# A change to a kernel

A Trainium2 kernel in raw Bass. Each change is traced through the code before it is run; then its result is given, and at the end why.

## The inputs

The reference program's inputs, by name, type and shape:

~~~text
x: float32 [32, 100, 256]
ctx_1024: float32 [32, 361, 256]
L0_xattn_Wq: float32 [256, 256]
L0_xattn_bq: float32 [256]
L0_xattn_Wk: float32 [256, 256]
L0_xattn_bk: float32 [256]
L0_xattn_Wv: float32 [256, 256]
L0_xattn_bv: float32 [256]
L0_xattn_gamma: float32 [256]
L0_xattn_beta: float32 [256]
L0_ffn_ln_g: float32 [256]
L0_ffn_ln_b: float32 [256]
L0_ffn_rW: float32 [256, 8]
L0_ffn_rb: float32 [8]
L0_ffn_W1: float32 [8, 256, 512]
L0_ffn_b1: float32 [8, 512]
L0_ffn_W2: float32 [8, 512, 256]
L0_ffn_b2: float32 [8, 256]
~~~

## The kernel

This version passes the check below. Parts that the changes do not touch are left out, as marked.

~~~python
import concourse.bass as bass
from concourse import mybir
from contextlib import ExitStack
FP32 = mybir.dt.float32
BF16 = mybir.dt.bfloat16
I32 = mybir.dt.int32
U32 = mybir.dt.uint32
ALU = mybir.AluOpType
ACT = mybir.ActivationFunctionType
AXIS = mybir.AxisListType
B, Q, D = 32, 100, 256
KEYS = 361
H, DH = 16, 16
E, HF = 8, 512
# ... lines 15 to 26 left out
X_LOADS = [slice(0, FIRST), slice(FIRST, 12), slice(12, 22), slice(22, B)]
X_PER = {-1: 0, 0: 10, 1: 10}
TAIL_FROM = B - 2
X_PARTS = [slice(0, FIRST), slice(FIRST, 12), slice(12, B)]
SCORES_LAG, GUARD_LAG, VALUES_LAG = 3, 6, 9
QPAD = 128
NT = (2 * B * Q + E * 127) // 128
ROW = D + 2
CH = 16
EARLY = 24
GROUPS = [slice(0, EARLY), slice(EARLY, B)]
# ... lines 38 to 70 left out
def moment(turn, i, s):
    return lambda name: isinstance(turn, int) and EARLY_PLACE[name] == i * NG + s
# ... lines 73 to 80 left out
    before = [o for o in others if o[0] < at(name, here)]
# ... lines 82 to 85 left out
def pipeline(eng, iteration, first=1, last=9):
    for i in range(-3, 3 * first):
        iteration(0, i)
    with eng.Fori(first, last) as turn:
        for r in range(3):
            iteration(turn, r)
    for i in range(3 * last, 36):
        iteration(0, i)
def build(nc, x, ctx_t, wq_t, bq, wk_t, bk, wv_t, bv, gamma, beta, ln_g, ln_b, rw, rb, w1, b1, w2, b2,
          ident_d, route_c, sum_c, zscr, zf_d, odd_d, out):
    es = ExitStack()
    with es:
        def sem(name):
            return es.enter_context(nc.semaphore(name))
# ... lines 100 to 108 left out
        lnb_c = sb(es, "lnb_c", [128, 2])
        b1_s = sb(es, "b1_s", [128, E, 4])
        route_const, rw_scaled, shift_done, rb_shifted, b1_loaded, b1_shift, b1_shifted = (sem(k) for k in (
            "route_const", "rw_scaled", "shift_done", "rb_shifted", "b1_loaded", "b1_shift", "b1_shifted"))
        rb_s = sb(es, "rb_s", [Q, E])
        w1_s = sb(es, "w1_s", [128, 2, E, HF])
# ... lines 115 to 121 left out
        w1_loaded = sem("w1_loaded")
# ... lines 123 to 161 left out
        route_step, exp_ready, picks_ready, sums_done = (sem(k) for k in ("route_step", "exp_ready", "picks_ready", "sums_done"))
# ... lines 163 to 199 left out
        def gates(dve, group):
# ... lines 201 to 221 left out
        def local_places(dve, bank, group, before):
            v, part = nc.vector, GROUPS[group]
            wide = [Q, 2, part.stop - part.start, E]
# ... lines 225 to 234 left out
        with att:
# ... lines 236 to 284 left out
            pj = [pb(att, f"pj{k}", [128, 512]) for k in range(2)]
# ... lines 286 to 320 left out
            def _(sp):
# ... lines 322 to 332 left out
                pad_keys(slice(0, 1), stacks_padded)
# ... lines 334 to 337 left out
                def later_loads():
                    pad_keys(slice(1, 3), others_padded)
                    for dst, src in zip(row_c, (gamma, beta)):
                        sp.dma_start(dst[:], src.unsqueeze(0).broadcast_to([Q, D])).then_inc(tail_const, 16)
                def iteration(turn, i):
                    if isinstance(turn, int) and i == -1:
                        later_loads()
                    for s in range(NG):
                        early = moment(turn, i, s)
# ... lines 347 to 352 left out
                        for d in due(turn, i, s, -1, "SP", "zin"):
                            sp.wait_ge(z_stored[d.slot], 16 * d.turn + 16)
                            rows = zscr[d.slot].rearrange("h q w -> (h q w)").rearrange("(r n) -> r n", n=D)
                            sp.dma_start(z_in[:, d.slot], rows).then_inc(z_loaded[d.slot], 16)
                        for m in due(turn, i, s, 1, "SP", "max"):
                            sp.wait_ge(m_copied, m.index + 1)
                            sp.dma_start(q_stack[MROW:MROW + 3, m.slot, :, 0:Q], m_part[:]).then_inc(m_stacked[m.slot], 16)
                        for d in due(turn, i, s, -1, "SP", "zout"):
                            sp.wait_ge(z_step, Z_STEPS * d.index + Z_STEPS)
                            sp.dma_start(zscr[d.slot].rearrange("h q w -> q h w"), zn[:]).then_inc(z_stored[d.slot], 16)
                        for w in due(turn, i, s, 3, "SP", "q"):
                            sp.wait_ge(q_low_ready, w.index + 1)
                            after(sp, s_t_done, NG * w.index - NG * 2)
                            for g, p in enumerate(QPART):
                                sp.dma_start(q_stack[g:ROWS:len(PROD), w.slot].rearrange("r h k -> r (h k)"),
                                             q_part[:, w.slot, p].rearrange("p t k -> p (t k)")).then_inc(q_stacked[w.slot], 16)
                        for w in due(turn, i, s, 3, "SP", "k"):
                            sp.wait_ge(k_low_ready, w.index + 1)
                            after(sp, s_t_done, NG * w.index - NG * 2)
                            for g, p in enumerate(PROD):
                                sp.dma_start(k_stack[g:ROWS:len(PROD), w.slot].rearrange("r h k -> r (h k)"),
                                             k_part[:, w.slot, p].rearrange("p t k -> p (t k)")).then_inc(k_stacked[w.slot], 16)
                        for f in due(turn, i, s, -3, "SP", "zf"):
                            sp.wait_ge(zf_ready, f.index + 1)
                            sp.dma_start(zf_d[f.index, :, 0:D], zf_s[:, f.slot]).then_inc(zf_stored[f.slot], 16)
                            sp.wait_ge(x2_step, f.index + 1)
                            sp.dma_start(out[f.index], x_all[:, f.index]).then_inc(x2_stored, 16)
                        if early("store"):
                            store_gates(sp, 0)
                    if isinstance(turn, int) and i == 30:
                        sp.wait_ge(k_low_ready, B)
                        sp.dma_start(cst, route_c).then_inc(cst_loaded, 16)
                        sp.dma_start(sums, sum_c).then_inc(cst_loaded, 16)
                pipeline(sp, iteration, last=9)
                for k in range(3):
                    sp.wait_ge(zf_stored[k], 16 * len(range(k, B, 3)))
            @blk.gpsimd
            def _(pool):
                nc.gpsimd.memset(pad_rows[:], 1.0).then_inc(rows_written, 1)
                pool.wait_ge(rows_written, 1)
                nc.gpsimd.memset(pad_rows[0:MROW - ROWS], 0.0).then_inc(rows_written, 1)
                for n, (dst, fill) in enumerate(((half[:], -0.5), (unit[:], 1.0), (v_aug[:, :, :, DH:32], 0.0), (v_aug[:, :, :, DH:DH + 1], 1.0))):
                    nc.gpsimd.memset(dst, fill).then_inc(memsets, 1)
                    pool.wait_ge(memsets, n + 1)
                g = nc.gpsimd
                def inverse_deviation_x(k):
                    pool.wait_ge(ln0_step, 8 * (k + 1))
                    g.tensor_tensor(rstd0[:, X_PARTS[k]], ln0[0][:, X_PARTS[k]], half[:, 0:1].broadcast_to([Q, X_PARTS[k].stop - X_PARTS[k].start]), ALU.pow).then_inc(rstd0_ready, 1)
                inverse_deviation_x(0)
                def iteration(turn, i):
                    if isinstance(turn, int) and i == 2:
                        for k in range(4):
                            pool.wait_ge(x_loaded[k], 16)
                        pool.wait_ge(tail_const, 16 * 2)
                    for s in range(NG):
                        for b in due(turn, i, s, 1, "POOL", "m_low"):
                            pool.wait_ge(m_split, M_STEPS * b.index + 3)
                            g.tensor_tensor(m_low, m_rest[:], m_mid, ALU.subtract).then_inc(m_split, 1)
                        for e in due(turn, i, s, -2, "POOL", "xb"):
                            after(pool, y_step, 2 * e.index)
                            g.tensor_tensor(xb[:], x_all[:, e.index, :], row_c[1][:], ALU.add).then_inc(xbeta_ready, 1)
                        for b in due(turn, i, s, 1, "POOL", "m_rest"):
                            pool.wait_ge(m_split, M_STEPS * b.index + 1)
                            g.tensor_tensor(m_rest[:], negmax[:, b.slot], m_high, ALU.subtract).then_inc(m_split, 1)
                        for a in due(turn, i, s, 3, "POOL", "q_low"):
# ... lines 418 to 456 left out
            def _(pe):
# ... lines 458 to 482 left out
                def project_keys(a, t):
# ... lines 484 to 488 left out
                    for c in range(2):
                        last = nc.tensor.matmul(pj[1][:, 0:KEYS], wk_s[:, c, t * 128:t * 128 + 128],
                                                ct[:, a.slot, c, 0:KEYS], start=(c == 0), stop=(c == 1))
                    last.then_inc(k_done, 1)
                def transpose_rows(a):
# ... lines 494 to 497 left out
                    for c in range(2):
                        last = nc.tensor.transpose(pj[0][:, c * Q:c * Q + Q], drow[:, c * 128:c * 128 + 128], ident[0:Q, 0:Q])
                    last.then_inc(dt_done, 1)
                def project_queries(a):
                    pe.wait_ge(dt_copied, a.index + 1)
                    wait_bank_free(pj_low, "q", a)
                    for t in range(2):
                        for c in range(2):
                            last = nc.tensor.matmul(pj[0][:, t * Q:t * Q + Q], wq_s[:, c, t * 128:t * 128 + 128],
                                                    dt_s[:, c, :], start=(c == 0), stop=(c == 1))
                    last.then_inc(q_done, 1)
                def project_values(b, kt):
# ... lines 510 to 515 left out
                    bank = pj[1 - kt // 2]
                    for c in range(2):
                        last = nc.tensor.matmul(bank[:, kt % 2 * D:kt % 2 * D + D], ct[:, b.slot, c, kt * 128:kt * 128 + 128],
                                                wv_s[:, c, :], start=(c == 0), stop=(c == 1))
                    if kt > 0:
                        last.then_inc((v01_done, v2_done)[kt - 1], 1)
# ... lines 522 to 538 left out
                def scores(b, g):
# ... lines 540 to 543 left out
                    for j in range(4):
                        h = 4 * (g // KT) + j
                        last = nc.tensor.matmul(s_t[g % 2][:, j * Q:j * Q + Q], k_stack[:, b.slot, h, kt * 128:kt * 128 + 128],
                                                q_stack[:, b.slot, h, 0:Q], start=True, stop=True)
                    last.then_inc(s_t_done, 1)
                def values(b, quad):
# ... lines 550 to 553 left out
                    for kt in range(KT):
                        n = LAST if kt == KT - 1 else 128
                        for j in range(4):
                            last = nc.tensor.matmul(zt[32 * j:32 * j + 32, quad * Q:quad * Q + Q], v_aug[0:n, b.slot, kt * H + 4 * quad + j, :],
                                                    p_t[0:n, quad % 2, kt, j * Q:j * Q + Q], start=(kt == 0), stop=(kt == KT - 1))
                    last.then_inc(pv_done, 1)
                def z_rows(d):
                    pe.wait_ge(zt_copied, d.index + 1)
                    wait_bank_free(tr_users, "z", d)
                    for grp in range(G):
                        last = nc.tensor.transpose(tr[0:Q, grp * 128:grp * 128 + 128], zt_s[:, grp * Q:grp * Q + Q], ident[:])
                    last.then_inc(zrow_done, 1)
                def zf_transposed(f):
                    pe.wait_ge(zf_ready, f.index + 1)
                    wait_bank_free(tr_users, "zft", f)
                    for c in range(2):
                        last = nc.tensor.transpose(tr[:, c * Q:c * Q + Q], zf_s[:, f.slot, c * 128:c * 128 + 128], ident[0:Q, 0:Q])
                    last.then_inc(zft_done, 1)
                def router(f):
# ... lines 573 to 576 left out
                    for c in range(2):
                        last = nc.tensor.matmul(tr[0:Q, 256:256 + E], zft[:, c * Q:c * Q + Q], rw_s[:, c, :], start=(c == 0), stop=(c == 1))
                    last.then_inc(logits_done, 1)
                pe.wait_ge(memsets, 4)
                def iteration(turn, i):
                    for s in range(NG):
                        early = moment(turn, i, s)
                        n, g = lagging(turn, i, s, VALUES_LAG)
                        if n.valid() and g % KT == 0:
                            values(n, g // KT)
                        for t in range(2):
                            for a in due(turn, i, s, 3, "PE", f"k{t}"):
                                project_keys(a, t)
                        n, g = lagging(turn, i, s, SCORES_LAG)
                        if n.valid():
                            scores(n, g)
                        for kt in range(3):
                            for b in due(turn, i, s, 1, "PE", f"v{kt}"):
                                project_values(b, kt)
                        for a in due(turn, i, s, 3, "PE", "dt"):
                            transpose_rows(a)
                        for f in due(turn, i, s, -3, "PE", "router"):
                            router(f)
                        b = Batch(turn, i + 1)
                        for h in ROW_SLOTS[s] if b.valid() else ():
                            score_rows(b, h)
                        for d in due(turn, i, s, -1, "PE", "z"):
                            z_rows(d)
                        for f in due(turn, i, s, -3, "PE", "zft"):
                            zf_transposed(f)
                        for a in due(turn, i, s, 3, "PE", "q"):
                            project_queries(a)
                        for b in due(turn, i, s, 1, "PE", "max"):
                            if b.known and b.index == 0:
                                pe.wait_ge(rb_shifted, 1)
                            max_transposed(b)
                        if isinstance(turn, int) and (i, s) == (-2, 6):
                            pe.wait_ge(route_const, 64)
                            for c in range(2):
                                last = nc.tensor.matmul(tr[0:Q, 0:E], lnb_c[:, c:c + 1].broadcast_to([128, Q]), rw_in[:, c], start=(c == 0), stop=(c == 1))
                            last.then_inc(shift_done, 1)
                        if early("sum"):
                            pe.wait_ge(v01_biased, B)
                            sum_choices(pe, pj[1], 0)
                pipeline(pe, iteration)
            @blk.scalar
            def _(act):
                def rows_copied(a):
                    act.wait_ge(dt_done, a.index + 1)
                    after(act, q_done, a.index)
                    nc.scalar.activation(dt_s[:, :, :].rearrange("p c k -> p (c k)"), pj[0][:, 0:2 * Q], ACT.Copy).then_inc(dt_copied, 1)
                def queries_high(a):
                    act.wait_ge(q_done, a.index + 1)
                    after(act, q_stacked[a.slot], STACK_LOADS * a.turn)
                    for t in range(2):
                        nc.scalar.activation(q_part[:, a.slot, 0, t, 0:Q], pj[0][:, t * Q:t * Q + Q], ACT.Identity,
                                             bias=bq_s[:, t:t + 1]).then_inc(qh_ready, 1)
                    after(act, q_low_ready, a.index)
                    for t in range(2):
                        nc.scalar.activation(q_rest[:, t], pj[0][:, t * Q:t * Q + Q], ACT.Identity,
                                             bias=bq_s[:, t:t + 1]).then_inc(q_full_ready, 1)
                def keys_high(a, t):
                    act.wait_ge(k_done, 2 * a.index + 1 + t)
                    if t == 0:
                        after(act, k_stacked[a.slot], STACK_LOADS * a.turn)
                    nc.scalar.activation(k_part[:, a.slot, 0, t, 0:KEYS], pj[1][:, 0:KEYS], ACT.Identity,
                                         bias=bk_s[:, t:t + 1]).then_inc(kh_ready, 1)
                    if t == 0:
                        after(act, k_low_ready, a.index)
                    nc.scalar.activation(k_rest[:, t], pj[1][:, 0:KEYS], ACT.Identity,
                                         bias=bk_s[:, t:t + 1]).then_inc(k_full_ready, 1)
                def queries_middle(a):
# ... lines 649 to 653 left out
                def normalised(b, dst, ready):
                    nc.scalar.activation(dst[:], x_all[:, b.index, :], ACT.Identity, bias=nb0[:, bass.ds(b.index, 1)],
                                         scale=rstd0[:, bass.ds(b.index, 1)]).then_inc(ready, 1)
                def normalise_u(b):
                    act.wait_ge(nb_ready, b.index + 1)
                    after(act, x2_step, b.index)
                    nc.scalar.activation(y[:], u[:], ACT.Identity, bias=nb[:], scale=rstd[:]).then_inc(y_normalised, 1)
                def normalise_y(b):
# ... lines 662 to 665 left out
                    nc.scalar.activation(zf_s[:, b.slot], y[:], ACT.Identity, bias=nb2[:, 1:2], scale=rstd2[:, 1:2]).then_inc(zf_ready, 1)
                    nc.scalar.activation(x_all[:, b.index, :], y[:], ACT.Identity, bias=nb2[:, 0:1], scale=gain[:]).then_inc(x2_step, 1)
# ... lines 668 to 682 left out
                act.dma_start(lnb_c[:], ln_b).then_inc(route_const, 16)
# ... lines 684 to 686 left out
                def iteration(turn, i):
# ... lines 688 to 692 left out
                    if isinstance(turn, int) and 27 <= i < 31:
                        for e in (2 * (i - 27), 2 * (i - 27) + 1):
                            act.dma_start(w1_s[:, :, e, :], w1[e].rearrange("(c p) f -> p c f", p=128)).then_inc(w1_loaded, 16)
                    if isinstance(turn, int) and 31 <= i < 34:
                        last = i - 2
                        act.wait_ge(s_t_done, NG * (last + 1))
                        for e in range(E)[3 * (last % 3):3 * (last % 3) + 3]:
# ... lines 700 to 706 left out
                    for s in range(NG):
                        early = moment(turn, i, s)
# ... lines 709 to 754 left out
                        if early("exp"):
# ... lines 756 to 758 left out
            def _(dve):
# ... lines 760 to 790 left out
                def values_biased(b, last):
                    after(dve, v_ready, b.index)
                    if last:
                        dve.wait_ge(v2_done, b.index + 1)
                        v.tensor_tensor(v_raw[:, 2 * H:3 * H, :].rearrange("p h d -> p (h d)"), pj[0][:, 0:D],
                                        bv_s[:, :], ALU.add).then_inc(v2_biased, 1)
                    else:
                        dve.wait_ge(v01_done, b.index + 1)
                        bias2 = bv_s[:, :].unsqueeze(1).broadcast_to([128, 2, D])
                        v.tensor_tensor(v_raw[:, 0:2 * H, :].rearrange("p (t h) d -> p t (h d)", t=2), pj[1][:, :].rearrange("p (t n) -> p t n", t=2),
# ... lines 801 to 851 left out
                def early_prefix():
# ... lines 853 to 856 left out
                    route(dve, v.tensor_copy(cum[0][:, 16:, :], sum_rows(pj[1], 256, 0)))
# ... lines 858 to 861 left out
                def early_lanes(m):
                    c, half_part = m // 2, slice(m % 2 * EARLY // 2, (m % 2 + 1) * EARLY // 2)
# ... lines 864 to 868 left out
                def iteration(turn, i):
                    for s in range(NG):
                        early = moment(turn, i, s)
                        firsts, seconds = (due(turn, i, s, -2, "DVE", name) for name in ("var", "var2"))
                        for e in firsts:
                            dve.wait_ge(stats_done, 2 * e.index + 1)
                        for e in seconds:
                            dve.wait_ge(stats_done, 2 * e.index + 2)
                        n, g = lagging(turn, i, s, GUARD_LAG)
                        if n.valid() and g % KT == 0:
                            guard(n, g // KT)
                        for b in due(turn, i, s, 1, "DVE", "v"):
                            values_cleaned(b)
                        if isinstance(turn, int) and i == -3 and s == 0:
                            x_variance(0)
                            x_offset(0)
                        if isinstance(turn, int) and i in (-1, 0, 1) and s < X_PER[i]:
                            b0 = 12 + sum(X_PER[j] for j in range(-1, i)) + s
                            for k in (2, 3):
                                if b0 == X_LOADS[k].start:
                                    dve.wait_ge(x_loaded[k], 16)
                            x_sums(range(b0, b0 + 1))
                        if isinstance(turn, int) and (i, s) == (-1, 0):
                            dve.wait_ge(route_const, 64)
                            for c in range(2):
                                v.tensor_scalar(rw_s[:, c], rw_in[:, c], lng_c[:, c:c + 1], None, ALU.mult).then_inc(rw_scaled, 1)
                            dve.wait_ge(shift_done, 1)
                            v.tensor_tensor(rb_s[:], rb_s[:], tr[0:Q, 0:E], ALU.add).then_inc(rb_shifted, 1)
                        if early("ask"):
                            dve.wait_ge(logits_ready, EARLY)
                            ask_exponentials(dve, 0)
                        if early("prob"):
                            probabilities(dve, 0)
                        for c in range(2):
                            if early(f"choose{c}"):
                                choose(dve, 0, c)
                        if early("gates"):
                            gates(dve, 0)
                        if early("prefix"):
                            early_prefix()
                        if early("local"):
                            local_places(dve, pj[1], 0, cum[1][:, 15:15 + EARLY, :])
                        for m in range(4):
                            if early(f"lanes{m}"):
                                early_lanes(m)
                        b = Batch(turn, i + 1)
                        heads_now = ROW_SLOTS[s] if b.valid() else ()
                        for h in heads_now[:1]:
                            row_max(b, h)
                        for e in firsts:
                            aggregate(e, 0)
                        for e in seconds:
                            aggregate(e, 1)
                        for h in heads_now[1:]:
                            row_max(b, h)
                        for e in firsts:
                            variance(e, 0)
                        for e in seconds:
                            variance(e, 1)
                        for d in due(turn, i, s, -1, "DVE", "z"):
                            z_denominator(d)
                            z_reciprocal(d)
                            z_normalised(d)
                        for e in due(turn, i, s, -2, "DVE", "stats"):
                            statistics(e, 0)
                        for e in due(turn, i, s, -2, "DVE", "stats2"):
                            statistics(e, 1)
                        for b in due(turn, i, s, 1, "DVE", "v01"):
# ... lines 937 to 954 left out
        with ffn:
            tile_hot = sb(ffn, "tile_hot", [Q, 4, CH, NT], BF16)
            moved = sb(ffn, "moved", [Q, 2, B, E])
            shift = sb(ffn, "shift", [Q, 2, B])
# ... lines 959 to 963 left out
            lane_late = sb(ffn, "lane_late", [Q, 2, LATE, 128], BF16)
            picked = sb(ffn, "picked", [Q, 4, CH, 2, NT], BF16)
            slot_c = sb(ffn, "slot_c", [128, NT])
            idx_t = [sb(ffn, f"idx_t{k}", [128, NT]) for k in range(2)]
            idx_g = sb(ffn, "idx_g", [128, 4], U32)
            idx_s = sb(ffn, "idx_s", [128, 2], U32)
            zg = sb(ffn, "zg", [128, 4, ROW])
            second = sb(ffn, "second", [128, NT])
            gate = sb(ffn, "gate", [128, 4])
            b1_k = sb(ffn, "b1_k", [128, 2, 4])
            w1_k = sb(ffn, "w1_k", [128, 2, 2, HF])
            zeros = sb(ffn, "zeros", [128, 640])
            zgt = sb(ffn, "zgt", [128, 2, 2 * 128])
            hidt = sb(ffn, "hidt", [128, 2, HF])
            ys = sb(ffn, "ys", [128, 2, D])
            p_zt = pb(ffn, "p_zt", [128, 512])
            p_h = [pb(ffn, f"p_h{k}", [128, 512]) for k in range(2)]
            p_y = [pb(ffn, f"p_y{k}", [128, 512]) for k in range(2)]
            p_r = pb(ffn, "p_r", [128, 512])
            picked_done = sem("picked_done")
            tile_hot_ready, lanes_late, number_ready, query_ready = (sem(k) for k in ("tile_hot_ready", "lanes_late", "number_ready", "query_ready"))
            tiles_known = sem("tiles_known")
            idx_g_ready, idx_s_ready = sem("idx_g_ready"), sem("idx_s_ready")
            gathered = [sem(f"gathered{k}") for k in range(4)]
            scattered = [sem(f"scattered{k}") for k in range(2)]
            zeros_ready, odd_added = sem("zeros_ready"), sem("odd_added")
            zgt_done, zgt_copied, up_done, b1_ready, gelu_done = (sem(k) for k in ("zgt_done", "zgt_copied", "up_done", "b1_ready", "gelu_done"))
            w1_copied = sem("w1_copied")
            gate_ready, y_biased, down_done, y_ready = (sem(k) for k in ("gate_ready", "y_biased", "down_done", "y_ready"))
            blk = ffn.enter_context(nc.Block())
            @blk.sync
            def _(sp):
                sp.dma_start(b1_s[:], b1).then_inc(b1_loaded, 16)
                sp.wait_ge(zeros_ready, 1)
                sp.dma_start(odd_d.rearrange("b q d -> (b q d)").rearrange("(p r n) -> p r n", p=128, n=640),
                             zeros[:].unsqueeze(1).broadcast_to([128, B * Q * D // (128 * 640), 640])).then_inc(odd_zeroed, 16)
                store_gates(sp, 1)
            N_W2 = 16 * (E + 1)
            def tiles(eng, step):
                for k in range(4):
                    step(Tile(0, k))
                with eng.Fori(1, (NT - 9) // 4) as turn:
                    for r in range(4):
                        step(Tile(turn, r))
                for k in range(NT - 9, NT):
                    step(Tile(0, k))
            @blk.tensor
            def _(pe):
                def shift_biases(experts):
                    for e in experts:
                        for j in range(4):
                            for c in range(2):
                                last = nc.tensor.matmul(p_y[1][:, 4 * e + j:4 * e + j + 1], w1_s[:, c, e, j * 128:j * 128 + 128],
                                                        lnb_c[:, c:c + 1], start=(c == 0), stop=(c == 1))
                    last.then_inc(b1_shift, 1)
                pe.wait_ge(w1_loaded, 16 * E)
                shift_biases(range(0, E // 2))
                sum_choices(pe, p_r, 1)
                shift_biases(range(E // 2, E))
                pe.wait_ge(lanes_early, 4)
                for n in range(2 * B):
                    c, b = n // B, n % B
                    if n % CH == 0:
                        pe.wait_ge(number_ready, n // CH + 1)
                        pe.wait_ge(query_ready, n // CH + 1)
                    if n == EARLY:
                        pe.wait_ge(lanes_late, 1)
                    hot = lane_early[:, c, b] if b < EARLY else lane_late[:, c, b - EARLY]
                    last = nc.tensor.matmul(p_y[0][:, 0:2 * NT], hot, picked[:, n // CH, n % CH].rearrange("q a t -> q (a t)"),
                                            start=(n == 0), stop=(n == 2 * B - 1))
                last.then_inc(picked_done, 1)
                def rows_transposed(k):
                    pe.wait_ge(gathered[k.ring], 16 * k.turn + 16)
                    after(pe, zgt_copied, k.index)
                    for c in range(2):
                        last = nc.tensor.transpose(p_zt[:, c * 128:c * 128 + 128], zg[:, k.ring, c * 128:c * 128 + 128], ident[:])
                    last.then_inc(zgt_done, 1)
                def expert(k):
                    return pe.value_load(te_i[0:1, bass.ds(k.index, 1)], min_val=0, max_val=E - 1)
                def up(k):
                    pe.wait_ge(w1_copied, 2 * k.index + 2)
                    pe.wait_ge(zgt_copied, k.index + 1)
                    after(pe, gelu_done, 4 * (k.index - 1))
                    for j in range(4):
                        for c in range(2):
                            last = nc.tensor.matmul(p_h[k.slot][:, j * 128:j * 128 + 128],
                                                    w1_k[:, k.slot, c, j * 128:j * 128 + 128],
                                                    zgt[:, k.slot, c * 128:c * 128 + 128], start=(c == 0), stop=(c == 1))
                    last.then_inc(up_done, 1)
                def down(k, e):
                    after(pe, y_biased, k.index - 1)
                    for c in range(4):
                        pe.wait_ge(gelu_done, 4 * k.index + c + 1)
                        last = nc.tensor.matmul(p_y[k.slot][:, 0:D], hidt[:, k.slot, c * 128:c * 128 + 128], w2_s[:, bass.ds(e, 1), c, :].rearrange("p e f -> p (e f)"),
                                                start=(c == 0), stop=(c == 3))
                    last.then_inc(down_done, 1)
# ... lines 1060 to 1072 left out
            def _(act):
# ... lines 1074 to 1082 left out
                def gelu(k):
# ... lines 1084 to 1086 left out
                    for j in range(4):
                        nc.scalar.activation(hidt[:, k.slot, j * 128:j * 128 + 128], p_h[k.slot][:, j * 128:j * 128 + 128], ACT.Gelu,
                                             bias=b1_k[:, k.slot, j:j + 1]).then_inc(gelu_done, 1)
# ... lines 1090 to 1099 left out
            def _(pool):
                nc.gpsimd.memset(zeros[:], 0.0).then_inc(zeros_ready, 1)
                gathers = [pool.alloc_register(f"gathers{k}") for k in range(2)]
                scatters = [pool.alloc_register(f"scatters{k}") for k in range(2)]
                pool.reg_mov(gathers[0], 1)
                pool.reg_mov(scatters[0], 1)
                zf_rows = zf_d.rearrange("b q d -> (b q) d")
                out_rows = out.rearrange("b q d -> (b q) d")
                odd_rows = odd_d.rearrange("b q d -> (b q) d")
                def gather(k):
                    pool.wait_ge(idx_g_ready, k.index + 1 if k.known else gathers[k.slot])
                    pool.reg_add(gathers[1 - k.slot], gathers[k.slot], 1)
                    pool.indirect_dma_start(zg[:, k.ring, :], None, zf_rows, bass.IndirectOffsetOnAxis(idx_g[:, k.ring:k.ring + 1], 0),
                                            bounds_check=B * Q - 1).then_inc(gathered[k.ring], 16)
                pool.wait_ge(gates_stored, 32)
                for c in range(4):
                    gather(Tile(0, c))
                pool.wait_ge(x2_stored, 16 * B)
                pool.wait_ge(odd_zeroed, 16)
                def step(k):
                    if not k.known or k.index + 4 < NT:
                        gather(k.later(4))
                    if k.known and k.index == 0:
                        return
                    k = k.later(-1)
                    pool.wait_ge(y_ready, k.index + 1 if k.known else scatters[k.slot])
                    pool.reg_add(scatters[1 - k.slot], scatters[k.slot], 1)
                    pool.indirect_dma_start((out_rows, odd_rows)[k.slot], bass.IndirectOffsetOnAxis(idx_s[:, k.slot:k.slot + 1], 0), ys[:, k.slot, :], None,
                                            bounds_check=B * Q - 1, oob_is_err=False, compute_op=ALU.add).then_inc(scattered[k.slot], 16)
                tiles(pool, step)
                step(Tile(0, NT))
                for s in range(2):
                    pool.wait_ge(scattered[s], 16 * len(range(s, NT, 2)))
                wide = [t.rearrange("b q d -> (b q d)").rearrange("(r n) -> r n", n=2048) for t in (out, odd_d)]
                pool.dma_start(wide[0], wide[1], accum_op=ALU.add, max_dma_last_dim=8192).then_inc(odd_added, 16)
                pool.wait_ge(odd_added, 16)
            @blk.vector
            def _(dve):
                v = nc.vector
                def step(ins):
                    route(dve, ins)
                ask_exponentials(dve, 1)
                for k in range(2):
                    v.memset(late[k][:, 0:7, :], 0.0).then_inc(route_step, 1)
                    v.memset(ends[k][:, 0:4], 0.0).then_inc(route_step, 1)
                    routed[0] += 2
                step(v.tensor_copy(late[0][:, 7, :], cum[1][:, 15 + EARLY, :]))
                probabilities(dve, 1)
                choose(dve, 1, 0)
                choose(dve, 1, 1)
                gates(dve, 1)
                dve.wait_ge(sums_done, 2)
                step(v.tensor_copy(late[0][:, 8:8 + LATE, :], sum_rows(p_r, 256, 1)))
                at = 0
                for k in (1, 2, 4):
                    step(v.tensor_tensor(late[1 - at][:, 7:16, :], late[at][:, 7:16, :], late[at][:, 7 - k:16 - k, :], ALU.add))
                    at = 1 - at
                step(v.tensor_tensor(late[1 - at][:, 15:16, :], late[at][:, 15:16, :], late[at][:, 7:8, :], ALU.add))
                count = late[1 - at][:, 15, :]
                step(v.tensor_tensor(over[:], count.unsqueeze(2).broadcast_to([Q, E, B]), steps.unsqueeze(1).broadcast_to([Q, E, B]), ALU.is_gt))
                step(v.tensor_reduce(ends[0][:, 4:], over[:], AXIS.X, ALU.add))
                en = 0
                for k in (1, 2, 4):
                    step(v.tensor_tensor(ends[1 - en][:, 4:], ends[en][:, 4:], ends[en][:, 4 - k:4 + E - k], ALU.add))
                    en = 1 - en
                first = ends[en][:, 3:3 + E]
                local_places(dve, p_r, 1, late[at][:, 7:7 + LATE, :])
                step(v.tensor_tensor(moved[:], choice, first.unsqueeze(1).unsqueeze(1).broadcast_to([Q, 2, B, E]), ALU.mult))
                step(v.tensor_reduce(shift[:], moved[:], AXIS.X, ALU.add))
                step(v.tensor_tensor(tile_of, tile_of, shift[:], ALU.add))
# ... lines 1170 to 1184 left out
                def to_places():
                    dve.wait_ge(picked_done, 1)
                    step(v.tensor_copy(idx_t[0][:], p_y[0][:, 0:NT]))
                    step(v.scalar_tensor_tensor(slot_c[:], idx_t[0][:], float(Q), p_y[0][:, NT:2 * NT], ALU.mult, ALU.add))
                    cd = slot_c[:]
                    step(v.tensor_scalar(idx_t[0][:], cd, float(B * Q), -float(B * Q), ALU.is_gt, ALU.mult))
                    step(v.tensor_tensor(idx_t[0][:], idx_t[0][:], cd, ALU.add))
                    step(v.tensor_scalar(idx_t[0][:], idx_t[0][:], -1.0, 0.0, ALU.add, ALU.max))
                    for c in range(4):
                        to_gather(Tile(0, c))
                    step(v.tensor_scalar(second[:], cd, float(B * Q), None, ALU.is_gt))
                    step(v.tensor_scalar(idx_t[1][:], cd, 0.0, float(4 * B * Q), ALU.is_equal, ALU.mult))
                    step(v.tensor_tensor(idx_t[1][:], idx_t[1][:], idx_t[0][:], ALU.add))
                def to_gather(k):
                    v.tensor_scalar(idx_g[:, k.ring:k.ring + 1], idx_t[0][:, bass.ds(k.index, 1)], 0.0, None, ALU.add).then_inc(idx_g_ready, 1)
                def gating(k):
                    dve.wait_ge(zgt_done, k.index + 1)
                    v.tensor_tensor(zg[:, k.ring, D + 1:D + 2], zg[:, k.ring, D + 1:D + 2], zg[:, k.ring, D:D + 1], ALU.subtract).then_inc(gate_ready, 1)
                    dve.wait_ge(gate_ready, 2 * k.index + 1)
                    v.tensor_scalar(gate[:, k.ring:k.ring + 1], second[:, bass.ds(k.index, 1)], zg[:, k.ring, D + 1:D + 2], zg[:, k.ring, D:D + 1],
                                    ALU.mult, ALU.add).then_inc(gate_ready, 1)
                def weights(k):
                    e = dve.value_load(te_i[0:1, bass.ds(k.index, 1)], min_val=0, max_val=E - 1)
                    after(dve, up_done, k.index - 1)
                    for c in range(2):
                        v.tensor_scalar(w1_k[:, k.slot, c], w1_s[:, c, bass.ds(e, 1), :].rearrange("p e f -> p (e f)"), lng_c[:, c:c + 1], None, ALU.mult).then_inc(w1_copied, 1)
                    after(dve, gelu_done, 4 * (k.index - 1))
                    v.tensor_scalar(b1_k[:, k.slot], b1_s[:, bass.ds(e, 1), :].rearrange("p e f -> p (e f)"), 0.0, None, ALU.add).then_inc(b1_ready, 1)
                def result(k):
                    e = dve.value_load(te_i[0:1, bass.ds(k.index, 1)], min_val=0, max_val=E - 1)
                    after(dve, scattered[k.slot], 16 * k.pair)
                    v.tensor_scalar(idx_s[:, k.slot:k.slot + 1], idx_t[1][:, bass.ds(k.index, 1)], 0.0, None, ALU.add).then_inc(idx_s_ready, 1)
                    dve.wait_ge(down_done, k.index + 1)
                    dve.wait_ge(idx_s_ready, k.index + 1)
                    v.tensor_tensor(ys[:, k.slot], p_y[k.slot][:, 0:D], b2_s[:, bass.ds(e, 1), :].rearrange("p e f -> p (e f)"), ALU.add).then_inc(y_biased, 1)
                    dve.wait_ge(y_biased, k.index + 1)
                    v.tensor_scalar(ys[:, k.slot], ys[:, k.slot], gate[:, k.ring:k.ring + 1], None, ALU.mult).then_inc(y_ready, 1)
                def tile_step(k):
                    if not k.known or k.index >= 1:
                        result(k.later(-1))
                    if not k.known or k.index + 2 < NT:
                        weights(k.later(2))
                        gating(k.later(2))
                    if not k.known or k.index + 6 < NT:
                        to_gather(k.later(6))
                dve.wait_ge(w2_loaded, N_W2)
                dve.wait_ge(w1_loaded, 16 * E)
                dve.wait_ge(b1_loaded, 16)
                dve.wait_ge(b1_shift, 2)
                v.tensor_tensor(b1_s[:].rearrange("p e j -> p (e j)"), b1_s[:].rearrange("p e j -> p (e j)"), p_y[1][:, 0:4 * E], ALU.add).then_inc(b1_shifted, 1)
                dve.wait_ge(b1_shifted, 1)
                weights(Tile(0, 0))
                weights(Tile(0, 1))
                to_places()
                for c in range(2):
                    gating(Tile(0, c))
                    to_gather(Tile(0, c + 4))
                tiles(dve, tile_step)
                result(Tile(0, NT - 1))
ROW_COUNTS = (2, 2, 2, 0, 2, 2, 2, 2, 2, 0, 0, 0)
PE_PLACE = {"v0": 1, "v1": 2, "v2": 0, "k0": 5, "k1": 10, "dt": 2, "q": 6, "z": 7, "zft": 3, "router": 6, "max": 12}
ACT_PLACE = {"drow": 1, "k0": 6, "k1": 11, "dt": 3, "q": 8, "q_mid": 9, "k_mid": 13, "zt": 5, "zft": 4, "td": 5, "u": 6, "y": 14, "max": 11, "m_high": 8, "m_mid": 10}
DVE_PLACE = {"stats": 4, "var": 5, "stats2": 9, "var2": 12, "v2": 0, "v01": 1, "v": 9, "logits": 6, "z": 7, "v_aug": 9}
POOL_PLACE = {"u": 2, "k_low": 13, "rstd": 3, "y": 4, "q_low": 10, "rstd2": 13, "t": 13, "k_rest": 12, "q_rest": 6, "m_rest": 9, "m_low": 11, "xb": 3}
SP_PLACE = {"zf": 1, "ctx": 5, "q": 10, "k": 11, "zout": 3, "max": 6, "zin": 10}
PLACE = {"PE": PE_PLACE, "ACT": ACT_PLACE, "DVE": DVE_PLACE, "POOL": POOL_PLACE, "SP": SP_PLACE}
EARLY_PLACE = {"ask": 375, "exp": 383, "prob": 385, "choose0": 387, "choose1": 392, "gates": 395, "sum": 396, "prefix": 401, "local": 401, "lanes0": 401, "lanes1": 404, "lanes2": 404, "lanes3": 404, "store": 402}
TAIL = {"PE": {"z": 8, "zft": 5, "router": 7}, "ACT": {"td": 15, "u": 8, "y": 10, "zft": 5}, "DVE": {"z": 8, "stats": 5, "var": 7, "stats2": 8, "logits": 9}, "POOL": {"u": 3, "rstd": 4, "xb": 2, "y": 7, "rstd2": 12}, "SP": {"zout": 9, "zf": 3}}
def kernel(**inputs):
    import numpy as np
    import concourse.bacc as bacc
    from concourse.bass_utils import run_bass_kernel_spmd
    def lay(w):
        return np.ascontiguousarray(np.asarray(w).T.reshape(2, 128, D).transpose(1, 0, 2))
    order = np.arange(D).reshape(8, 2, DH).transpose(1, 2, 0).reshape(-1)
    p = {k.replace("L0_", ""): np.asarray(v) for k, v in inputs.items()}
    ctx = p["ctx_1024"]
    arrays = {
        "x": p["x"],
        "ctx_t": np.ascontiguousarray(ctx.transpose(0, 2, 1).reshape(B, 2, 128, KEYS).transpose(0, 2, 1, 3)),
        "wq_t": lay(p["xattn_Wq"][order]), "bq": p["xattn_bq"][order].reshape(2, 128).T,
        "wk_t": lay(p["xattn_Wk"][order]), "bk": p["xattn_bk"][order].reshape(2, 128).T,
        "wv_t": lay(p["xattn_Wv"]), "bv": p["xattn_bv"],
        "gamma": p["xattn_gamma"], "beta": p["xattn_beta"],
        "ln_g": p["ffn_ln_g"].reshape(2, 128).T, "ln_b": p["ffn_ln_b"].reshape(2, 128).T, "rw": p["ffn_rW"], "rb": p["ffn_rb"],
        "w1": p["ffn_W1"], "b1": np.ascontiguousarray(p["ffn_b1"].reshape(E, 4, 128).transpose(2, 0, 1)), "w2": p["ffn_W2"], "b2": p["ffn_b2"],
        "ident_d": np.eye(128, dtype=np.float32),
        "route_c": np.concatenate([np.tile(np.concatenate([np.arange(E, 0, -1), 128 * np.arange(B), np.arange(128)]), (Q, 1)),
                                   1 + np.arange(Q)[:, None]], 1).astype(np.float32),
        "sum_c": np.concatenate([np.triu(np.ones((Q, Q)), 1), np.ones((Q, Q))], 1).astype(np.float32),
    }
    nc = bacc.Bacc("TRN2", target_bir_lowering=False, num_devices=1)
    args = {k: nc.dram_tensor("in_" + k, a.shape, mybir.dt.from_np(a.dtype), kind="ExternalInput").ap() for k, a in arrays.items()}
    args["zscr"] = nc.dram_tensor("zscr", [3, H, Q, DH], FP32, kind="Internal").ap()
    args["zf_d"] = nc.dram_tensor("zf_d", [B, Q, ROW], FP32, kind="Internal").ap()
    args["odd_d"] = nc.dram_tensor("odd_d", [B, Q, D], FP32, kind="Internal").ap()
    args["out"] = nc.dram_tensor("out_x", [B, Q, D], FP32, kind="ExternalOutput").ap()
    build(nc, **args)
    r = run_bass_kernel_spmd(nc, [{"in_" + k: np.ascontiguousarray(a) for k, a in arrays.items()}], core_ids=[0])
    return r.results[0]["out_x"]
~~~

## The check

Each version is built for the chip and then run in the instruction-level simulator with its race detector on. The run must end, and the outputs must be finite and agree with the reference within bounds. A version can fail by a data race, a semaphore race, a deadlock, NaN or inf, wrong values, a read of memory that it has not written, or a refusal by the build. The simulator fills memory that was never written with NaN and refuses most reads of bytes that still belong to an earlier tile.

## Change 1, to the kernel above

~~~diff
--- before.py
+++ after.py
@@ -383,6 +383,7 @@
                         sp.wait_ge(k_low_ready, B)
                         sp.dma_start(cst, route_c).then_inc(cst_loaded, 16)
                         sp.dma_start(sums, sum_c).then_inc(cst_loaded, 16)
+                        sp.dma_start(b1_s[:], b1).then_inc(b1_loaded, 16)
                 pipeline(sp, iteration, last=9)
                 for k in range(3):
                     sp.wait_ge(zf_stored[k], 16 * len(range(k, B, 3)))
@@ -615,6 +616,14 @@
                             for c in range(2):
                                 last = nc.tensor.matmul(tr[0:Q, 0:E], lnb_c[:, c:c + 1].broadcast_to([128, Q]), rw_in[:, c], start=(c == 0), stop=(c == 1))
                             last.then_inc(shift_done, 1)
+                        for e in range(E):
+                            if early(f"shift{e}"):
+                                pe.wait_ge(w1_loaded, 16 * E)
+                                for j in range(4):
+                                    for c in range(2):
+                                        last = nc.tensor.matmul(pj[1][:, 448 + 4 * e + j:449 + 4 * e + j], w1_s[:, c, e, j * 128:j * 128 + 128],
+                                                                lnb_c[:, c:c + 1], start=(c == 0), stop=(c == 1))
+                                last.then_inc(b1_shift, 1)
                         if early("sum"):
                             pe.wait_ge(v01_biased, B)
                             sum_choices(pe, pj[1], 0)
@@ -902,6 +911,10 @@
                         for c in range(2):
                             if early(f"choose{c}"):
                                 choose(dve, 0, c)
+                        if early("bias"):
+                            dve.wait_ge(b1_loaded, 16)
+                            dve.wait_ge(b1_shift, E)
+                            v.tensor_tensor(b1_s[:].rearrange("p e j -> p (e j)"), b1_s[:].rearrange("p e j -> p (e j)"), pj[1][:, 448:480], ALU.add).then_inc(b1_shifted, 1)
                         if early("gates"):
                             gates(dve, 0)
                         if early("prefix"):
@@ -993,7 +1006,6 @@
             blk = ffn.enter_context(nc.Block())
             @blk.sync
             def _(sp):
-                sp.dma_start(b1_s[:], b1).then_inc(b1_loaded, 16)
                 sp.wait_ge(zeros_ready, 1)
                 sp.dma_start(odd_d.rearrange("b q d -> (b q d)").rearrange("(p r n) -> p r n", p=128, n=640),
                              zeros[:].unsqueeze(1).broadcast_to([128, B * Q * D // (128 * 640), 640])).then_inc(odd_zeroed, 16)
@@ -1009,17 +1021,7 @@
                     step(Tile(0, k))
             @blk.tensor
             def _(pe):
-                def shift_biases(experts):
-                    for e in experts:
-                        for j in range(4):
-                            for c in range(2):
-                                last = nc.tensor.matmul(p_y[1][:, 4 * e + j:4 * e + j + 1], w1_s[:, c, e, j * 128:j * 128 + 128],
-                                                        lnb_c[:, c:c + 1], start=(c == 0), stop=(c == 1))
-                    last.then_inc(b1_shift, 1)
-                pe.wait_ge(w1_loaded, 16 * E)
-                shift_biases(range(0, E // 2))
                 sum_choices(pe, p_r, 1)
-                shift_biases(range(E // 2, E))
                 pe.wait_ge(lanes_early, 4)
                 for n in range(2 * B):
                     c, b = n // B, n % B
@@ -1229,13 +1231,10 @@
                         to_gather(k.later(6))
                 dve.wait_ge(w2_loaded, N_W2)
                 dve.wait_ge(w1_loaded, 16 * E)
-                dve.wait_ge(b1_loaded, 16)
-                dve.wait_ge(b1_shift, 2)
-                v.tensor_tensor(b1_s[:].rearrange("p e j -> p (e j)"), b1_s[:].rearrange("p e j -> p (e j)"), p_y[1][:, 0:4 * E], ALU.add).then_inc(b1_shifted, 1)
+                to_places()
                 dve.wait_ge(b1_shifted, 1)
                 weights(Tile(0, 0))
                 weights(Tile(0, 1))
-                to_places()
                 for c in range(2):
                     gating(Tile(0, c))
                     to_gather(Tile(0, c + 4))
@@ -1248,7 +1247,7 @@
 POOL_PLACE = {"u": 2, "k_low": 13, "rstd": 3, "y": 4, "q_low": 10, "rstd2": 13, "t": 13, "k_rest": 12, "q_rest": 6, "m_rest": 9, "m_low": 11, "xb": 3}
 SP_PLACE = {"zf": 1, "ctx": 5, "q": 10, "k": 11, "zout": 3, "max": 6, "zin": 10}
 PLACE = {"PE": PE_PLACE, "ACT": ACT_PLACE, "DVE": DVE_PLACE, "POOL": POOL_PLACE, "SP": SP_PLACE}
-EARLY_PLACE = {"ask": 375, "exp": 383, "prob": 385, "choose0": 387, "choose1": 392, "gates": 395, "sum": 396, "prefix": 401, "local": 401, "lanes0": 401, "lanes1": 404, "lanes2": 404, "lanes3": 404, "store": 402}
+EARLY_PLACE = {"ask": 375, "exp": 383, "prob": 385, "choose0": 387, "choose1": 392, "gates": 395, "sum": 396, "prefix": 401, "local": 401, "lanes0": 401, "lanes1": 404, "lanes2": 404, "lanes3": 404, "store": 402, "shift0": 402, "shift1": 404, "shift2": 406, "shift3": 408, "shift4": 410, "shift5": 412, "shift6": 414, "shift7": 416, "bias": 429}
 TAIL = {"PE": {"z": 8, "zft": 5, "router": 7}, "ACT": {"td": 15, "u": 8, "y": 10, "zft": 5}, "DVE": {"z": 8, "stats": 5, "var": 7, "stats2": 8, "logits": 9}, "POOL": {"u": 3, "rstd": 4, "xb": 2, "y": 7, "rstd2": 12}, "SP": {"zout": 9, "zf": 3}}
 def kernel(**inputs):
     import numpy as np
~~~

### Trace

1. The hunks, in order.
 - SP, attention block, i == 30: loads `b1_s` and raises `b1_loaded` by 16.
 - PE, attention block: at moments `shift0`..`shift7`, waits on `w1_loaded`, writes `pj[1][:, 448:480]` four columns at a time, and raises `b1_shift` once per expert.
 - DVE, attention block: at `bias`, adds `pj[1][:, 448:480]` into `b1_s` and raises `b1_shifted`.
 - ffn SP: the old load of `b1_s` goes.
 - ffn PE: `shift_biases` into `p_y[1]` goes, with its `w1_loaded` wait.
 - ffn DVE: the old add goes with its two waits; `to_places()` moves ahead of `weights`.
 - `EARLY_PLACE` gains nine moments, 402 to 429.

2. Do the new moments occur? `moment` tests `EARLY_PLACE[name] == i * NG + s` with an integer turn. `ROW_COUNTS` has 12 entries and the scores run in KT = 3 by four quads, so NG = 12. 402 is (33, 6), 404 is (33, 8), 408 is (34, 0), 416 is (34, 8) and 429 is (35, 9). `pipeline` unrolls `range(3 * last, 36)` = 27..35 with turn 0. Each of the eight shifts and the bias therefore occurs exactly once.

3. Is `b1_s` loaded before it is used? It is allocated in `es`, outside both blocks. SP issues the load at i = 30, and DVE executes `dve.wait_ge(b1_loaded, 16)` before the add. The semaphore has one increment, of 16, and the Trainium skill's DMA page says that the full 16 means all data landed. `sp.wait_ge(k_low_ready, B)` precedes it on SP and only delays it. No other printed writer of `b1_s` remains, since the ffn load is gone. This closes.

4. Are the matmul operands ready? ACT issues experts 0 to 7 in pairs at i = 27..30, each adding 16, so `w1_loaded` reaches 128 = 16 * E. PE waits for exactly that in each shift. `lnb_c` arrived under `route_const`, whose value 64 PE already awaited at (-2, 6). Shapes: stationary [128, 128], moving [128, 1], output [128, 1]. For e = 0, j = 0 the column is 448; for e = 3, j = 2 it is 462; for e = 7, j = 3 it is 479. All lie inside the 512-column bank. Each column takes a start and a stop over two matmuls, and no other group is left open between them in that bank.

5. Semaphore counts: `b1_shift` rises 8 times and DVE waits for E = 8. `b1_shifted` rises once, and the ffn waits for 1. The add has one SBUF and one PSUM input, both 32 columns wide, which VectorE may take. Its output is the same `b1_s` range, element for element.

6. Does moving `to_places()` break anything? It waits on `picked_done` and reads `p_y[0]`. The first writer of `p_y[0]` afterwards is `down(0)`, which waits on `gelu_done`, behind `up`, behind `w1_copied`, behind `weights`, now after `to_places` on DVE. PE's `picked_done` does not need `weights`, so no cycle appears there. `b1_shifted` is awaited before `weights` reads `b1_s`. PE's removed `w1_loaded` wait is covered by its earlier wait in the shifts.

7. Who else holds `pj[1]` around place 402? PE runs `sum_choices(pe, pj[1], 0)` at 396 = (33, 0). DVE at 401 = (33, 5) runs `early_prefix()`, with `sum_rows(pj[1], 256, 0)`, then `local_places(dve, pj[1], 0, ...)`, which is handed the same bank. With EARLY * E = 24 * 8 = 192, the region from 256 would end at 448. The column choice thus avoids overwriting: 448:480 looks free. The bodies of `sum_choices` and `local_places` are left out, so the lower region is not followed further.

8. Disjoint columns do not settle a bank. The Trainium skill's PSUM page says TensorE writing and VectorE reading one bank in the same quadrant at once collide even at disjoint columns, and must be guarded by semaphore. The shifts write all 128 partitions; the DVE reads cover Q = 100 rows, in all four quadrants. Is shift0 ordered after DVE's reads?

9. The wait at shift0 is `pe.wait_ge(w1_loaded, 16 * E)`, raised by DMA completion for loads issued by i = 30. It carries no news of DVE's reads at 401. `pe.wait_ge(v01_biased, B)` at the sum precedes the DVE reads, since those follow the sum. Other PE work between 396 and 402: scores at lag 3 end at step 386 and values at lag 9 start their last quad by step 392, so none remain. `zf_transposed(30)` may fall at 401; it waits on `zf_ready` 31, raised by ACT, and on the `tr` bank being free. The DVE input feeding that, `var2` of batch 30, is at 32 * 12 + 12 = 396, before the prefix at 401. The bank wait concerns `tr`, whose previous result, `z` of batch 31, is read by DVE at 32 * 12 + 8 = 392, also before the prefix.

10. The routers at 403 and later waits of batch 31 likewise come after shift0 or stem from statistics work. No printed line increments a semaphore after `early_prefix` or `local_places` that PE awaits before 402. The `route` increments on `route_step` happen there, yet shift0 contains no wait on `route_step`. Place numbers are only positions in each engine's own stream, so 402 after 401 orders nothing between PE and DVE.

11. Run it: PE finishes the sum and, after the transpose of batch 30, issues shift0's 8 small matmuls into `pj[1]`. DVE, released by the sum's completion, may still be at its `tensor_copy` from `pj[1][.., 256..]` or inside `local_places`. Both accesses hit one bank in the same quadrants with nothing between. The later shift1 at 404 has the same exposure if DVE is late. The end of the chain is sound: the `bias` read waits for all eight shifts.

12. Weighing: loads, counts, shapes and the ffn reordering hold. The fault found is the missing order between DVE's reads of `pj[1]` at 401 and PE's shift0 at 402. It would be met before any later stage, and the values themselves would come out right if the accesses did not collide. What remains uncertain is a left-out wait or a detector that looks only at bytes. The forecast is a data race in the form of a PSUM bank conflict.

Verdict before the run: it fails with a data race (chance of passing: 27 in 100).

### Result

The version failed with a data race.

~~~text
PsumBankConflict: PSUM bank conflict (core 0): PE WRITE(pj1) and the earlier DVE READ(pj1) both use PSUM bank 5, partitions 0-31, and nothing orders them: the earlier instruction is DVE instruction #1263 and engine PE is only synchronized with DVE instructions through #1260.
Prior Instruction I-6135 : DVE TensorCopy out=[dt.float32@ct_set+1664:[[2304, 100], [1, 192]]] in=[dt.float32@pj1_set+256:[[512, 100], [1, 192]]]  update:S[route_step]++1
Current Instruction I-3493 :  PE Matmult wait:S[w1_loaded]>=128 out=[dt.float32@pj1_set+448:[[512, 128], [1, 1]]] in=[dt.float32@lnb_c_set:[[2, 128], [1, 1]], dt.float32@w1_s_set:[[8192, 128], [1, 128]]] start_tensor_calc=True stop_tensor_calc=False tile_size=(128, 128) tile_position=(0, 0) 
~~~

## Trying a fix

Steps 8 to 10 found it: PE's `pj1_set+448` matmul waits only on `w1_loaded`, while DVE #1263 reads `pj1_set+256`. PE needs news from after `local_places`, which also gets `pj[1]`; `lanes_early` is likely first raised in `early_lanes(0)`, next in DVE's stream.

~~~diff
--- before.py
+++ after.py
@@ -620,4 +620,5 @@
                             if early(f"shift{e}"):
                                 pe.wait_ge(w1_loaded, 16 * E)
+                                pe.wait_ge(lanes_early, 1)
                                 for j in range(4):
                                     for c in range(2):
~~~

The first `lanes_early` increment should follow both the prefix copy and the local-place reads, so every shift comes after them. PE already needs four increments in the ffn block. The new risk is a deadlock if DVE work up to 401 needs PE work after 402; the printed places show no such need, since `logits` of batch 30 is at 405. The left-out body of `early_lanes` and the reordered ffn start remain smaller risks. Chance of passing: 85 in 100.

The patched version passed the check.

The run confirms that the wait for `lanes_early` orders every shift after the DVE reads of `pj[1]` at 401, without a deadlock; the patched version was not run on a chip. That the first increment follows these reads was a guess at the left-out `early_lanes`, which the pass supports. This cures the fault and keeps the whole change. It gives up overlap of `shift0` with `early_prefix`, `local_places` and `early_lanes(0)`. No other printed place needs mending.

## Why change 1 failed

The deciding rule stands in the message: a PE write and an earlier DVE read that both use one PSUM bank and quadrant, with nothing ordering them, are reported; by the Trainium skill's PSUM page a TensorE write and a VectorE access to one bank and quadrant at once raise `PSUM_COLLISION`, and colliding reads mostly get wrong data. By that page a chip would raise the error whenever the two overlap in time (not run). Before the change, the printed lines had no PE write to `pj[1]` after the sum.

The trace in hindsight. The forecast was right, by the real cause. Steps 8 to 10 decided it.

Two figures recounted: the last scores fall at 383 + 3 = 386, and the last `values` at 381 + 9 = 390, within the trace's bound of 392.

Step 9's account of the `zft` waits rested on the left-out `due` and `wait_bank_free`. The result settles that doubt, since PE knew too little of DVE at `shift0`. It also settles that the detector goes by bank. The message does not test the exposure from `local_places` or of `shift1`. The patched version puts its wait ahead of every shift, and it passed, but no run tested those two alone.

To carry over. When matmuls are moved into spare columns of a PSUM bank that VectorE or ScalarE still reads or writes in the same quadrants, look for a wait on PE, direct or through another engine, that is met only after those accesses; disjoint columns and later place numbers on another engine give no order.
